# Reordering of the per-step work on the Pool, Activation, Vector and Tensor queues in the SSD group loop of the decoder layer

A Trainium2 kernel in raw Bass, reviewed for correctness before it was run.

## The reference

~~~python
import numpy as np
import jax
import jax.numpy as jnp
def _softmax(x, axis=-1):
    return jax.nn.softmax(x, axis=axis)
def _gelu(x):
    return jax.nn.gelu(x, approximate=True)
def _silu(x):
    return jax.nn.silu(x)
def _sigmoid(x):
    return jax.nn.sigmoid(x)
def _layernorm(x, axis=-1, eps=1e-05):
    m = jnp.mean(x, axis=axis, keepdims=True)
    v = jnp.var(x, axis=axis, keepdims=True)
    return (x - m) / jnp.sqrt(v + eps)
def _scatter_add(tgt, idx, src, axis=0):
    return tgt.at[idx].add(src)
def _segment_sum(src, seg, n):
    return jax.ops.segment_sum(src, seg, n)
kernel_name = 'mk_decoder_preln_d1_seqx_r8_ff43dc'
def setup_inputs(seed: int=0):
    np.random.seed(seed)
    _w = jnp.asarray
    def _rec_inputs():
        import jax
        import jax.numpy as jnp
        _rk = jax.random.key(seed)
        x = -0.000125 + 0.9999 * jax.random.normal(jax.random.fold_in(_rk, 1), (2, 256, 512), jnp.float32)
        _lenS = 256 - jax.random.randint(jax.random.fold_in(_rk, 7), (2,), 0, max(1, 256 // 4) + 1, jnp.int32)
        _lenS2 = 512 - jax.random.randint(jax.random.fold_in(_rk, 8), (2,), 0, max(1, 512 // 4) + 1, jnp.int32)
        _ctx_4096P = jax.random.normal(jax.random.fold_in(_rk, 11), (2, 16, 512), jnp.float32)
        _ctx_4096c = jax.random.dirichlet(jax.random.fold_in(_rk, 511), 0.3 * jnp.ones((16,), jnp.float32), (2, 512))
        _ctx_4096t = jnp.einsum('bsk,bkd->bsd', _ctx_4096c, _ctx_4096P)
        _ctx_4096t = _ctx_4096t * jax.lax.rsqrt(jnp.mean(jnp.square(_ctx_4096t)) + 1e-12) * 0.953939
        ctx_4096 = -5.72187e-05 + 0.999849 * (_ctx_4096t + 0.3 * jax.random.normal(jax.random.fold_in(_rk, 611), (2, 512, 512), jnp.float32))
        return (x, ctx_4096)
    x, ctx_4096 = _rec_inputs()
    def _L0_attn_setup():
        import jax, jax.numpy as jnp
        import numpy as np
        H_M, P_M, G_M, N_M, K_CONV, CHUNK = (128, 64, 8, 128, 4, 128)
        D_MODEL = 512
        D_INNER = H_M * P_M
        CONV_DIM = D_INNER + 2 * G_M * N_M
        PROJ_DIM = D_INNER + CONV_DIM + H_M
        EPS = 1e-05
        def segsum(x):
            l = x.shape[-1]
            xe = jnp.broadcast_to(x[..., None], x.shape + (l,))
            m1 = jnp.tril(jnp.ones((l, l), dtype=bool), -1)
            s = jnp.cumsum(jnp.where(m1, xe, 0.0), axis=-2)
            m2 = jnp.tril(jnp.ones((l, l), dtype=bool), 0)
            return jnp.where(m2, s, -jnp.inf)
        def causal_conv(x, w, bconv):
            k = w.shape[1]
            s = x.shape[1]
            xp = jnp.pad(x, ((0, 0), (k - 1, 0), (0, 0)))
            y = sum((xp[:, i:i + s, :] * w[:, i] for i in range(k)))
            return y + bconv
        key = jax.random.key(seed)
        ks = jax.random.split(key, 8)
        B_, S = (1, 256)
        sc = 0.02
        return {'x': jax.random.normal(ks[0], (B_, S, D_MODEL), dtype=jnp.float32), 'norm_w': jnp.ones((D_MODEL,), dtype=jnp.float32), 'in_proj_w': jax.random.normal(ks[1], (PROJ_DIM, D_MODEL), dtype=jnp.float32) * sc, 'conv_w': jax.random.normal(ks[2], (CONV_DIM, K_CONV), dtype=jnp.float32) * 0.2, 'conv_b': jnp.zeros((CONV_DIM,), dtype=jnp.float32), 'dt_bias': jax.random.uniform(ks[3], (H_M,), dtype=jnp.float32) * 0.1, 'A_log': jnp.log(1.0 + 15.0 * jax.random.uniform(ks[4], (H_M,), dtype=jnp.float32)), 'Dp': jnp.ones((H_M,), dtype=jnp.float32), 'gnorm_w': jnp.ones((D_INNER,), dtype=jnp.float32), 'out_proj_w': jax.random.normal(ks[5], (D_MODEL, D_INNER), dtype=jnp.float32) * sc}
    _L0_attn_all = _L0_attn_setup()
    _L0_attn_in = {k: v for k, v in _L0_attn_all.items() if k in ('norm_w', 'in_proj_w', 'conv_w', 'conv_b', 'dt_bias', 'A_log', 'Dp', 'gnorm_w', 'out_proj_w')}
    del _L0_attn_all
    def _L0_xattn_setup():
        import jax, jax.numpy as jnp
        import numpy as np
        QMIN = 0.0
        QMAX = 255.0
        def fake_quant(x, scale, zp):
            s = scale.reshape(())
            z = zp.reshape(())
            q = jnp.clip(jnp.round(x / s + z), QMIN, QMAX)
            return (q - z) * s
        key = jax.random.key(seed)
        k1, k2 = jax.random.split(key)
        B, M, K, N = (4, 256, 512, 512)
        x1 = jax.random.normal(k1, (B, M, K), dtype=jnp.float32)
        x2 = jax.random.normal(k2, (B, K, N), dtype=jnp.float32)
        x1_scale = jnp.full((1,), 8.0 / 255.0, dtype=jnp.float32)
        x1_zp = jnp.full((1,), 128.0, dtype=jnp.float32)
        x2_scale = jnp.full((1,), 8.0 / 255.0, dtype=jnp.float32)
        x2_zp = jnp.full((1,), 128.0, dtype=jnp.float32)
        return {'x1': x1, 'x2': x2, 'x1_scale': x1_scale, 'x1_zp': x1_zp, 'x2_scale': x2_scale, 'x2_zp': x2_zp}
    _L0_xattn_all = _L0_xattn_setup()
    _L0_xattn_in = {k: v for k, v in _L0_xattn_all.items() if k in ('x1_scale', 'x1_zp', 'x2_scale', 'x2_zp')}
    del _L0_xattn_all
    def _L0_ffn_setup():
        import jax, jax.numpy as jnp
        import numpy as np
        B, L, H, Dh, M = (4, 256, 16, 32, 128)
        D = H * Dh
        key = jax.random.key(seed)
        kx, ku, kd, kp = jax.random.split(key, 4)
        x = jax.random.normal(kx, (B, L, D), dtype=jnp.float32)
        up = jax.random.normal(ku, (H, Dh, M), dtype=jnp.float32)
        down = jax.random.normal(kd, (H, M, Dh), dtype=jnp.float32)
        perm = jax.random.permutation(kp, D)
        return {'x': x, 'up': up, 'down': down, 'perm': perm}
    _L0_ffn_all = _L0_ffn_setup()
    _L0_ffn_in = {k: v for k, v in _L0_ffn_all.items() if k in ('up', 'down', 'perm')}
    del _L0_ffn_all
    return {'x': x, 'ctx_4096': ctx_4096, 'L0_attn_norm_w': _L0_attn_in['norm_w'], 'L0_attn_in_proj_w': _L0_attn_in['in_proj_w'], 'L0_attn_conv_w': _L0_attn_in['conv_w'], 'L0_attn_conv_b': _L0_attn_in['conv_b'], 'L0_attn_dt_bias': _L0_attn_in['dt_bias'], 'L0_attn_A_log': _L0_attn_in['A_log'], 'L0_attn_Dp': _L0_attn_in['Dp'], 'L0_attn_gnorm_w': _L0_attn_in['gnorm_w'], 'L0_attn_out_proj_w': _L0_attn_in['out_proj_w'], 'L0_xattn_x1_scale': _L0_xattn_in['x1_scale'], 'L0_xattn_x1_zp': _L0_xattn_in['x1_zp'], 'L0_xattn_x2_scale': _L0_xattn_in['x2_scale'], 'L0_xattn_x2_zp': _L0_xattn_in['x2_zp'], 'L0_ffn_up': _L0_ffn_in['up'], 'L0_ffn_down': _L0_ffn_in['down'], 'L0_ffn_perm': _L0_ffn_in['perm']}
def reference(x, ctx_4096, L0_attn_norm_w, L0_attn_in_proj_w, L0_attn_conv_w, L0_attn_conv_b, L0_attn_dt_bias, L0_attn_A_log, L0_attn_Dp, L0_attn_gnorm_w, L0_attn_out_proj_w, L0_xattn_x1_scale, L0_xattn_x1_zp, L0_xattn_x2_scale, L0_xattn_x2_zp, L0_ffn_up, L0_ffn_down, L0_ffn_perm):
    import jax
    import jax.numpy as jnp
    def _L0_attn_ref(x, norm_w, in_proj_w, conv_w, conv_b, dt_bias, A_log, Dp, gnorm_w, out_proj_w):
        import jax, jax.numpy as jnp
        import numpy as np
        H_M, P_M, G_M, N_M, K_CONV, CHUNK = (128, 64, 8, 128, 4, 128)
        D_MODEL = 512
        D_INNER = H_M * P_M
        CONV_DIM = D_INNER + 2 * G_M * N_M
        PROJ_DIM = D_INNER + CONV_DIM + H_M
        EPS = 1e-05
        def segsum(x):
            l = x.shape[-1]
            xe = jnp.broadcast_to(x[..., None], x.shape + (l,))
            m1 = jnp.tril(jnp.ones((l, l), dtype=bool), -1)
            s = jnp.cumsum(jnp.where(m1, xe, 0.0), axis=-2)
            m2 = jnp.tril(jnp.ones((l, l), dtype=bool), 0)
            return jnp.where(m2, s, -jnp.inf)
        def causal_conv(x, w, bconv):
            k = w.shape[1]
            s = x.shape[1]
            xp = jnp.pad(x, ((0, 0), (k - 1, 0), (0, 0)))
            y = sum((xp[:, i:i + s, :] * w[:, i] for i in range(k)))
            return y + bconv
        b, s, _ = x.shape
        residual = x
        h = x * jax.lax.rsqrt(jnp.mean(x * x, axis=-1, keepdims=True) + EPS) * norm_w
        proj = jnp.einsum('bsd,od->bso', h, in_proj_w)
        gate = proj[..., :D_INNER]
        hBC = proj[..., D_INNER:D_INNER + CONV_DIM]
        dt = proj[..., D_INNER + CONV_DIM:]
        hBC = jax.nn.silu(causal_conv(hBC, conv_w, conv_b))
        hid = hBC[..., :D_INNER].reshape(b, s, H_M, P_M)
        B = hBC[..., D_INNER:D_INNER + G_M * N_M].reshape(b, s, G_M, N_M)
        C = hBC[..., D_INNER + G_M * N_M:].reshape(b, s, G_M, N_M)
        dt = jax.nn.softplus(dt + dt_bias)
        A = -jnp.exp(A_log)
        pad = -s % CHUNK
        D_res = Dp[None, None, :, None] * hid
        hid_dt = hid * dt[..., None]
        A_full = A[None, None, :] * dt
        def padseq(t):
            return jnp.pad(t, [(0, 0), (0, pad)] + [(0, 0)] * (t.ndim - 2))
        hid_dt, A_full, Bp, Cp = (padseq(hid_dt), padseq(A_full), padseq(B), padseq(C))
        S = s + pad
        c, l = (S // CHUNK, CHUNK)
        hc = hid_dt.reshape(b, c, l, H_M, P_M)
        Ac = A_full.reshape(b, c, l, H_M).transpose(0, 3, 1, 2)
        rep = H_M // G_M
        Bh = jnp.repeat(Bp.reshape(b, c, l, G_M, N_M), rep, axis=3)
        Ch = jnp.repeat(Cp.reshape(b, c, l, G_M, N_M), rep, axis=3)
        A_cs = jnp.cumsum(Ac, axis=-1)
        L = jnp.exp(segsum(Ac))
        M = jnp.einsum('bcihn,bcjhn->bcijh', Ch, Bh) * jnp.transpose(L, (0, 2, 3, 4, 1))
        Y_diag = jnp.einsum('bcijh,bcjhp->bcihp', M, hc)
        decay_states = jnp.exp(A_cs[..., -1:] - A_cs)
        states = jnp.einsum('bclhn,bhcl,bclhp->bchpn', Bh, decay_states, hc)
        A_last = jnp.pad(A_cs[..., -1], ((0, 0), (0, 0), (1, 0)))
        decay_chunk = jnp.exp(segsum(A_last))
        states_cat = jnp.concatenate([jnp.zeros_like(states[:, :1]), states], axis=1)
        prev_states = jnp.einsum('bhij,bjhpn->bihpn', decay_chunk, states_cat)[:, :-1]
        Y_off = jnp.einsum('bclhn,bchpn,bhcl->bclhp', Ch, prev_states, jnp.exp(A_cs))
        y = (Y_diag + Y_off).reshape(b, S, H_M, P_M)[:, :s] + D_res
        y = y.reshape(b, s, D_INNER)
        yg = y * jax.nn.silu(gate)
        gsz = D_INNER // G_M
        ygr = yg.reshape(b, s, G_M, gsz)
        ygr = ygr * jax.lax.rsqrt(jnp.mean(ygr * ygr, axis=-1, keepdims=True) + EPS)
        y = ygr.reshape(b, s, D_INNER) * gnorm_w
        out = jnp.einsum('bsd,od->bso', y, out_proj_w)
        return residual + out
    def _L0_xattn_ref(x1, x2, x1_scale, x1_zp, x2_scale, x2_zp):
        import jax, jax.numpy as jnp
        import numpy as np
        QMIN = 0.0
        QMAX = 255.0
        def fake_quant(x, scale, zp):
            s = scale.reshape(())
            z = zp.reshape(())
            q = jnp.clip(jnp.round(x / s + z), QMIN, QMAX)
            return (q - z) * s
        q1 = fake_quant(x1, x1_scale, x1_zp)
        q2 = fake_quant(x2, x2_scale, x2_zp)
        return jnp.matmul(q1, q2)
    def _L0_ffn_ref(x, up, down, perm):
        import jax, jax.numpy as jnp
        import numpy as np
        B, L, H, Dh, M = (4, 256, 16, 32, 128)
        D = H * Dh
        b, l, Dm = x.shape
        h, d = (up.shape[0], up.shape[1])
        unperm = jnp.argsort(perm)
        t = x.reshape(b * l, Dm)
        t = t[:, perm]
        t = t.reshape(b * l, h, d)
        t = jnp.einsum('bhd,hdm->bhm', t, up)
        t = jax.nn.gelu(t, approximate=False)
        t = jnp.einsum('bhm,hmd->bhd', t, down)
        t = t.reshape(b * l, h * d)
        t = t[:, unperm]
        out = t.reshape(b, l, Dm)
        return out
    x = x + _L0_attn_ref(_layernorm(x, axis=-1), L0_attn_norm_w, L0_attn_in_proj_w, L0_attn_conv_w, L0_attn_conv_b, L0_attn_dt_bias, L0_attn_A_log, L0_attn_Dp, L0_attn_gnorm_w, L0_attn_out_proj_w)
    x = x + _L0_xattn_ref(_layernorm(x, axis=-1), ctx_4096, L0_xattn_x1_scale, L0_xattn_x1_zp, L0_xattn_x2_scale, L0_xattn_x2_zp)
    x = x + _L0_ffn_ref(_layernorm(x, axis=-1), L0_ffn_up, L0_ffn_down, L0_ffn_perm)
    return x
_drawn_inputs = setup_inputs
def setup_inputs(seed=0):
    import zlib
    import numpy as np
    out = dict(_drawn_inputs(seed))
    spreads = {'L0_attn_norm_w': (1.0, 0.2),
     'L0_attn_conv_b': (0.0, 0.1),
     'L0_attn_Dp': (1.0, 0.2),
     'L0_attn_gnorm_w': (1.0, 0.2)}
    factors = {}
    for name, (base, spread) in spreads.items():
        noise = np.random.default_rng([zlib.crc32(name.encode()), seed]).standard_normal(out[name].shape)
        drawn = base * np.exp(spread * noise) if base else spread * noise
        out[name] = jnp.asarray(drawn.astype(out[name].dtype))
    for name, factor in factors.items():
        out[name] = (out[name] * factor).astype(out[name].dtype)
    return out
~~~

## The kernel before

This version passed the check below.

Parts that the change does not touch are left out, as marked.

~~~python
from contextlib import ExitStack
import concourse.bass as bass
from concourse import mybir
F32 = mybir.dt.float32
F32R = mybir.dt.float32r
BF16 = mybir.dt.bfloat16
I32 = mybir.dt.int32
ALU = mybir.AluOpType
ACT = mybir.ActivationFunctionType
P = 128
BATCH, SEQ, D = 2, 256, 512
TOK = BATCH * SEQ
TT = TOK // P
DK = D // P
GROUPS, HEADS, HD = 8, 128, 64
GH = HEADS // GROUPS
INNER = HEADS * HD
GC = INNER // GROUPS
CT = GC // P
STEPS = GROUPS * CT
TAPS = 4
PAR = TAPS + 1
NIN = 2 + 2 * CT
NCONV = 2 + CT
LEAD = 2
EPS = 1e-5
W_RING, RAW_RING = 6, 6
WO_RING, RAWO_RING = 4, 2
E_RING = 4
MASKED = -1e30
CTX = 512
FH, FD, FM = 16, 32, 128
MAGIC = 1.5 * 2.0 ** 23
B_STEP, C_STEP = 3, 5
def wait(eng, sem, value):
    if isinstance(value, int) and value <= 0:
        return
# ... lines 38 to 51 left out
def param_slot(tile):
    return {"B": 0, "C": 1}.get(tile[0], 2 + tile[1])
def lagged(n, t, lag):
    return (n, t - lag) if t >= lag else (n - 1, t - lag + CT)
def before_start(n, t):
    return isinstance(n, int) and n < 0
def decoder_layer(nc, x, ctx_in, w_in, w_dt, w_out, conv_first, conv_par, norm_w, dt_bias, a_log, d_skip,
                  gnorm, quant, up, down, perm, perm_by_part, out):
    acs_dram = nc.dram_tensor("acs_rows", [HEADS, 3, BATCH, P], F32, kind="Internal").ap()
    with ExitStack() as ctx:
        def sb(name, shape, dt=F32):
            return ctx.enter_context(nc.sbuf_tensor(name, shape, dt))
        def psum(name, shape):
            return ctx.enter_context(nc.psum_tensor(name, shape, F32))
        def sem(name):
            return ctx.enter_context(nc.semaphore(name))
# ... lines 68 to 160 left out
        s_zhi = sem("z_hi_done")
        s_zlo = sem("z_lo_done")
        s_sq = sem("square_done")
        s_sqs = sem("square_sum_done")
# ... lines 165 to 276 left out
        def _(sp):
# ... lines 278 to 287 left out
            def load_in(n, tile):
                j = tile_index(n, tile)
                wait(sp, s_lo, j - RAW_RING + 1)
                sp.dma_start(raw[:, w_slot(n, tile), :], w_in[bass.ds(j, 1), :, :].rearrange("a p c -> (a p) c"))\
                  .then_inc(s_raw[w_slot(n, tile)], 16)
            def load_out(m, q):
                wait(sp, s_olo, CT * m + q - RAWO_RING + 1)
                sp.dma_start(rawo[:, q % RAWO_RING, :], w_out[bass.ds(CT * m + q, 1), :, :]
                             .rearrange("a p c -> (a p) c")).then_inc(s_rawo[q % RAWO_RING], 16)
            def load_rows(m, q):
                u = CT * m + q
                wait(sp, s_y, u - E_RING + 1)
                row = acs_dram[bass.ds(2 * u, 2), :, :, :].rearrange("h k b i -> (h k b i)")
                sp.dma_start(e[:, q % E_RING, :, :, :, :].rearrange("p h k b i -> p (h k b i)"),
                             row.partition_broadcast(P)).then_inc(s_rows[q % E_RING], 16)
            def load_context(c):
                wait(sp, s_q2, c - 1)
                sp.dma_start(craw[:, c % 2, :], ctx_in[c // DK, (c % DK) * P:(c % DK + 1) * P, :])\
                  .then_inc(s_ctx[c % 2], 16)
            def step(n, t):
                if not (is_first(n) and t < 2) and not (is_last(n) and t == CT - 1):
                    load_rows(*((n, t + 1) if t + 1 < CT else (n + 1, 0)))
                ahead = (n, t + 2) if t + 2 < CT else (n + 1, t + 2 - CT)
                if not (is_last(n) and t + 2 >= CT):
                    for tile in step_tiles(*ahead):
                        load_in(ahead[0], tile)
                if is_first(n):
# ... lines 315 to 329 left out
                    if t < 3:
                        return
                load_out(*lagged(n, t, 1))
            for tile in step_tiles(0, 0) + step_tiles(0, 1):
                load_in(0, tile)
# ... lines 335 to 352 left out
        def _(pool):
# ... lines 354 to 373 left out
            def split(j, slot):
                pool.wait_ge(s_hi, j + 1)
                wait(pool, s_in, j - W_RING + 1)
                pool.tensor_tensor(w_lo[:, slot, :], raw[:, slot, :], w_hi[:, slot, :].bitcast(F32),
                                   ALU.subtract).then_inc(s_lo, 1)
            def split_in(n, tile):
                split(tile_index(n, tile), w_slot(n, tile))
            def split_out(m, q):
                u = CT * m + q
                pool.wait_ge(s_ohi, u + 1)
                wait(pool, s_ou, u - WO_RING + 1)
                pool.tensor_tensor(wo_lo[:, q % WO_RING, :], rawo[:, q % RAWO_RING, :],
                                   wo_hi[:, q % WO_RING, :].bitcast(F32), ALU.subtract).then_inc(s_olo, 1)
            def rows_arrived(m, q):
                pool.wait_ge(s_rows[q % E_RING], 16 * (CT // E_RING * m + q // E_RING + 1))
            def mask_rows(m, q):
                for k in (0, 2):
                    d = e[:, q % E_RING, :, k, :, :]
                    last = pool.affine_select(out=d, in_=d, compare_op=ALU.is_ge, fill=MASKED, base=0,
                                              pattern=[[0, 2], [0, BATCH], [1, P]], channel_multiplier=-1)
                last.then_inc(s_msk, 1)
            def decays_off(m, q):
                u = CT * m + q
                pool.wait_ge(s_exp, 2 * u + 1)
                if q == 0:
                    pool.wait_ge(s_gm, 2 * m + 2)
                o = e[:, q % E_RING, :, 1, :, :].rearrange("p h b i -> p h (b i)")
                pool.tensor_tensor(o, o, gm[:, 1, :, :].rearrange("p b i -> p (b i)").unsqueeze(1)
                                   .broadcast_to([P, 2, BATCH * P]), ALU.mult).then_inc(s_mb, 1)
            def add_square(m, q):
                pool.wait_ge(s_sq, CT * m + q + 1)
                if q > 1:
                    pool.wait_ge(s_sqs, (CT - 1) * m + q - 1)
                pool.tensor_tensor(sqsum[:, :], sqsum[:, :], sq[:, :], ALU.add).then_inc(s_sqs, 1)
            def group_rms(m):
                pool.wait_ge(s_ms, m + 1)
                pool.tensor_tensor(rgrp[:, :], ssum[:, :], half[:, 0, :], ALU.pow).then_inc(s_r, 1)
            def context(c):
                pool.wait_ge(s_ctx[c % 2], 16 * (c // 2 + 1))
                if c == 0:
                    pool.wait_ge(s_qd, 1)
                a = craw[:, c % 2, :]
                pool.tensor_scalar(a, a, qd[:, 1:2], qs[:, 3:4], ALU.mult, ALU.add).then_inc(s_cs, 1)
                pool.wait_ge(s_cs, c + 1)
                pool.tensor_scalar(a, a, 0.0, 255.0, ALU.max, ALU.min).then_inc(s_cc, 1)
                pool.wait_ge(s_cc, c + 1)
                pool.tensor_scalar(q2[:, c, :], a, MAGIC, -(MAGIC + 128.0), ALU.add, ALU.add).then_inc(s_q2, 1)
            def start_residual(k):
                pool.wait_ge(s_u, k + 1)
                pool.tensor_tensor(res[:, k, :], res[:, k, :], u_in[:, k, :], ALU.add).then_inc(s_res, 1)
            def step(n, t):
                if t == 2 and not is_first(n):
                    group_rms(n - 1)
                ahead = (n, t + 1) if t + 1 < CT else (n + 1, 0)
                tiles = [] if is_last(n) and t + 1 == CT else step_tiles(*ahead)
                lead = is_first(n) and t < 3
                if tiles:
                    split_in(ahead[0], tiles[0])
                m, q = lagged(n, t, 2)
                if q and not lead:
                    add_square(m, q)
                if tiles:
                    split_in(ahead[0], tiles[1])
                if is_first(n) and t == 2:
                    rows_arrived(0, 0)
                    mask_rows(0, 0)
                    rows_arrived(0, 1)
                    mask_rows(0, 1)
                    decays_off(0, 0)
                if not (is_first(n) and t < 2):
                    decays_off(*lagged(n, t, 1))
                    rows_arrived(n, t)
                    split_out(m, q)
                    mask_rows(n, t)
                if len(tiles) > 2:
                    split_in(ahead[0], tiles[2])
                if is_first(n):
                    if t == 0:
                        for k in range(TT):
                            start_residual(k)
                    context(t)
            for j in range(2):
                split(j, j)
            for tile in step_tiles(0, 0):
                split_in(0, tile)
            for t in range(CT):
                step(0, t)
            with pool.Fori(1, GROUPS - 1) as n:
                for t in range(CT):
                    step(n, t)
            for t in range(CT):
                step(GROUPS - 1, t)
            last_m = GROUPS - 1
            add_square(last_m, CT - 2)
            split_out(last_m, CT - 2)
            decays_off(last_m, CT - 1)
            split_out(last_m, CT - 1)
            add_square(last_m, CT - 1)
            pool.wait_ge(s_iota, 2)
            pool.wait_ge(s_pk, 2)
            pool.wait_ge(s_in, LEAD + NIN * GROUPS - 2)
            for k in range(DK):
                pool.tensor_scalar(take[:, k, :], perm_row[:, :], dcol[:, k:k + 1], None, ALU.is_equal)\
                    .then_inc(s_tp, 1)
                pool.tensor_scalar(put[:, k, :], iota_row[:, :], perm_col[:, k:k + 1], None, ALU.is_equal)\
                    .then_inc(s_tp, 1)
            group_rms(last_m)
            for k, tiles in enumerate((slice(0, 2), slice(2, 4), slice(0, 2), slice(2, 4))):
                pool.wait_ge(s_ev, k + 1)
                pool.tensor_tensor(rstd[:, tiles], rstd[:, tiles], half[:, 0, tiles], ALU.pow).then_inc(s_ep, 1)
            pool.wait_ge(s_ep, 4)
            for j in range(4):
                r = slice(FD * j, FD * (j + 1))
                pool.wait_ge(s_uph, j + 1)
                pool.tensor_tensor(up_lo[r, :, j, :], up_raw[r, :, :], up_hi[r, :, j, :].bitcast(F32),
                                   ALU.subtract).then_inc(s_upl, 1)
        @block.scalar
        def _(act):
            def cast(j, slot, loaded):
                act.wait_ge(s_raw[slot], loaded)
                wait(act, s_in, j - W_RING + 1)
                act.activation(w_hi[:, slot, :], raw[:, slot, :], ACT.Copy).then_inc(s_hi, 1)
            def cast_in(n, tile):
                cast(tile_index(n, tile), w_slot(n, tile), raw_count(n, tile))
            def cast_out(m, q):
                act.wait_ge(s_rawo[q % RAWO_RING], (CT // RAWO_RING * 16) * m + 16 * (q // RAWO_RING + 1))
                wait(act, s_ou, CT * m + q - WO_RING + 1)
                act.activation(wo_hi[:, q % WO_RING, :], rawo[:, q % RAWO_RING, :], ACT.Copy).then_inc(s_ohi, 1)
            def tap0(n, tile):
# ... lines 503 to 505 left out
                if tile[0] == "h":
                    wait(act, s_z1, CT * n + tile[1] - 3)
                else:
                    act.wait_ge(s_sc, 2 * n + 2)
# ... lines 510 to 512 left out
            def tanh_of(c, order, dst):
                act.wait_ge(s_taps, c + 1)
                wait(act, s_conv, c - 1)
                act.activation(th[:, order % 2, :], dst, ACT.Tanh, scale=0.5).then_inc(s_cth, 1)
            def conv_tanh(n, tile):
                tanh_of(conv_index(n, tile), conv_order(n, tile), conv_dst(tile))
            def gate_tanh(m, q):
                act.wait_ge(s_in, tile_index(m, ("g", q)) + 1)
                wait(act, s_gate, CT * m + q)
                act.activation(gth[:, :], in_bank(m, ("g", q)), ACT.Tanh, scale=0.5).then_inc(s_gth, 1)
            def exps(m, q):
                u = CT * m + q
                act.wait_ge(s_msk, u + 1)
                if q == 0:
                    act.wait_ge(s_curg, 2 * m + 2)
                for late in (0, 1):
                    for hh in range(2):
                        for b in range(BATCH):
                            h = 2 * q + hh
                            a = e[:, q % E_RING, hh, 2, b, :] if late else e[:, q % E_RING, hh, 0:2, b, :]
                            last = act.activation(a, a, ACT.Exp, bias=nag[:, 2 * b + late, h:h + 1])
                    last.then_inc(s_exp, 1)
            def z_high_and_square(m, q):
                u = CT * m + q
                act.wait_ge(s_z, u + 1)
                wait(act, s_ou, u - 3)
                act.activation(z_hi[:, q % 4, :], z[:, q % 2, :], ACT.Copy,
                               scale=curs[:, CT + q:CT + q + 1]).then_inc(s_zhi, 1)
                if q == 0:
                    wait(act, s_ss, m)
                else:
                    wait(act, s_sqs, (CT - 1) * m + q - 1)
                act.activation(sqsum[:, :] if q == 0 else sq[:, :], z[:, q % 2, :], ACT.Square).then_inc(s_sq, 1)
            def dt_exp():
                act.wait_ge(s_dtv, 1)
                act.activation(sp_e, sp_a, ACT.Exp, scale=-1.0).then_inc(s_dta, 1)
            def dt_log():
                act.wait_ge(s_dtv, 2)
                act.activation(sp_l, sp_w, ACT.Ln).then_inc(s_dta, 1)
                act.preload_act_table(ACT.Exp)
                act.wait_ge(s_dta, 2)
                act.activation(sp_r, sp_l, ACT.Exp, scale=-1.0).then_inc(s_dta, 1)
            def step(n, t):
                ahead = (n, t + 1) if t + 1 < CT else (n + 1, 0)
                tiles = [] if is_last(n) and t + 1 == CT else step_tiles(*ahead)
                extra = {B_STEP + 1: ("B", B_STEP), C_STEP + 1: ("C", C_STEP)}.get(t)
                extra = None if is_last(n) else extra
                lead = is_first(n) and t < 3
                m, q = lagged(n, t, 2)
                if not (is_first(n) and t == 0):
                    gate_tanh(*lagged(n, t, 1))
                if tiles:
                    cast_in(ahead[0], tiles[0])
                if extra:
                    tap0(n, extra)
                if not lead:
                    z_high_and_square(m, q)
                if tiles:
                    cast_in(ahead[0], tiles[1])
                tap0(n, ("h", t))
                if extra:
                    conv_tanh(n, extra)
                if not lead:
                    exps(*lagged(n, t, 1))
                conv_tanh(n, ("h", t))
                if is_first(n) and t == 2:
                    exps(0, 0)
                    exps(0, 1)
                    z_high_and_square(0, 0)
                if not (is_first(n) and t < 2):
                    cast_out(m, q)
                if len(tiles) > 2:
                    cast_in(ahead[0], tiles[2])
            act.wait_ge(s_wdt, 16)
            act.activation(wo_hi[:, dt_slot, :], wdt_raw, ACT.Copy).then_inc(s_pa, 1)
            act.wait_ge(s_par, 16 * 8)
            act.activation(hcol[:, 2:3], hcol[:, 1:2], ACT.Exp).then_inc(s_pa, 1)
            cast(0, 0, 16)
            act.wait_ge(s_nT, TT)
            for k in range(DK):
                act.activation(h_hi[:, k, :], ps_o[:, k, :], ACT.Copy, scale=nw[:, k:k + 1]).then_inc(s_nhi, 1)
            cast(1, 1, 16)
            cast_in(0, ("h", 0))
            dt_exp()
            act.wait_ge(s_in, 1)
            act.activation(bc[:, 0, :], ps_in[:, 0, :], ACT.Identity, scale=conv0[:, 3:4], bias=conv0[:, 4:5])\
               .then_inc(s_tap0, 1)
            cast_in(0, ("g", 0))
            dt_log()
            act.wait_ge(s_in, 2)
            act.activation(bc[:, 1, :], ps_in[:, 1, :], ACT.Identity, scale=conv0[:, PAR + 3:PAR + 4],
                           bias=conv0[:, PAR + 4:PAR + 5]).then_inc(s_tap0, 1)
            for c in range(2):
                tanh_of(c, c, bc[:, c, :])
            for t in range(CT):
                step(0, t)
            with act.Fori(1, GROUPS - 1) as n:
                for t in range(CT):
                    step(n, t)
            for t in range(CT):
                step(GROUPS - 1, t)
            last_m = GROUPS - 1
            gate_tanh(last_m, CT - 1)
            z_high_and_square(last_m, CT - 2)
            exps(last_m, CT - 1)
            cast_out(last_m, CT - 2)
            cast_out(last_m, CT - 1)
            z_high_and_square(last_m, CT - 1)
            act.preload_act_table(ACT.Gelu)
            for t in range(TT):
                act.wait_ge(s_aff, t // 2 + 1)
                act.activation(e1[:, t, :], res[:, t, :], ACT.Identity, scale=qa[:, t:t + 1],
                               bias=qb[:, t:t + 1]).then_inc(s_x1, 1)
# ... lines 626 to 650 left out
        def _(dve):
# ... lines 652 to 746 left out
                taps_of(conv_index(n, tile), conv_dst(tile), in_bank(n, tile), curc, param_slot(tile) * PAR)
            def conv_silu(n, tile):
                silu_of(conv_index(n, tile), conv_order(n, tile), conv_dst(tile))
            def gated(m, q):
                dve.wait_ge(s_gth, CT * m + q + 1)
                dve.scalar_tensor_tensor(gate[:, q % 4, :], gth[:, :], 1.0, in_bank(m, ("g", q)), ALU.add, ALU.mult)\
                   .then_inc(s_gate, 1)
            def turned(m, q):
                u = CT * m + q
                dve.wait_ge(s_t, u + 1)
                wait(dve, s_y, u - 1)
                dve.tensor_tensor(
                    hdt[:, q % 2, :, :].rearrange("p c (h d) -> p c h d", h=2),
                    ps_t[:, :].rearrange("p (c h d) -> p c h d", c=TT, h=2),
                    dtg[:, :, 2 * q:2 * q + 2].unsqueeze(3).broadcast_to([P, TT, 2, HD]),
                    ALU.mult).then_inc(s_tf, 1)
            def masked_scores(n):
                wait(dve, s_mb, CT * n)
                dve.wait_ge(s_sc, 2 * n + 1)
                src = ps_t[:, :].rearrange("p (b i) -> p b i", b=BATCH)
                dve.tensor_scalar(gm[:, 0:2, :, :].rearrange("p k b i -> p b k i"),
                                  src.rearrange("p b (k i) -> p b k i", k=2), 0.25, None, ALU.mult).then_inc(s_gm, 1)
                dve.wait_ge(s_sc, 2 * n + 2)
                dve.tensor_scalar(gm[:, 2, :, :].rearrange("p b i -> p (b i)"), ps_y[:, 0:BATCH * P], 0.25, None,
                                  ALU.mult).then_inc(s_gm, 1)
            def decays_diagonal(m, q):
                u = CT * m + q
                dve.wait_ge(s_exp, 2 * u + 2)
                if q == 0:
                    dve.wait_ge(s_gm, 2 * m + 2)
                a = e[:, q % E_RING, :, 0::2, :, :].rearrange("p h k b i -> p h k (b i)")
                g = gm[:, 0::2, :, :].rearrange("p k b i -> p k (b i)").unsqueeze(1)\
                    .broadcast_to([P, 2, 2, BATCH * P])
                dve.tensor_tensor(a, a, g, ALU.mult).then_inc(s_ma, 1)
            def conv_params(n):
                wait(dve, s_tap0, LEAD + NCONV * n)
                dve.tensor_copy(curc[:, :], convp[:, bass.ds(n, 1), :].rearrange("p a c -> p (a c)"))\
                   .then_inc(s_curc, 1)
                dve.wait_ge(s_curc, n + 2)
            def group_params(n):
                wait(dve, s_exp, 2 * CT * n)
                wait(dve, s_tf, CT * n)
                dve.tensor_copy(dtg[:, :, :], dtT[:, :, bass.ds(n * GH, GH)]).then_inc(s_curg, 1)
                dve.tensor_copy(nag[:, :, :], naT[:, :, bass.ds(n * GH, GH)]).then_inc(s_curg, 1)
                dve.wait_ge(s_curg, 2 * n + 2)
            def ssd_params(m):
                wait(dve, s_zhi, CT * m)
                dve.tensor_copy(curs[:, :], skipgn[:, bass.ds(m, 1), :].rearrange("p a c -> p (a c)"))\
                   .then_inc(s_curs, 1)
                dve.wait_ge(s_curs, m + 1)
            def skip_and_gate(m, q):
                u = CT * m + q
                dve.wait_ge(s_y, u + 1)
                wait(dve, s_sq, u - 1)
                dve.scalar_tensor_tensor(z[:, q % 2, :], hid[:, q % 4, :], curs[:, q:q + 1], ps_y[:, :],
                                         ALU.mult, ALU.add).then_inc(s_z1, 1)
                dve.wait_ge(s_z1, u + 1)
                dve.tensor_tensor(z[:, q % 2, :], z[:, q % 2, :], gate[:, q % 4, :], ALU.mult).then_inc(s_z, 1)
            def z_low(m, q):
                u = CT * m + q
                dve.wait_ge(s_zhi, u + 1)
                wait(dve, s_ou, u - 3)
                dve.scalar_tensor_tensor(z_lo[:, q % 4, :], z[:, q % 2, :], curs[:, CT + q:CT + q + 1],
                                         z_hi[:, q % 4, :].bitcast(F32), ALU.mult, ALU.subtract).then_inc(s_zlo, 1)
            def mean_square(m):
                dve.wait_ge(s_ss, m + 1)
                dve.tensor_scalar(ssum[:, :], ps_t[:, 0:TT], 1.0 / (4 * GC), EPS, ALU.mult, ALU.add)\
                   .then_inc(s_ms, 1)
            def add_output(t):
                dve.scalar_tensor_tensor(res[:, t, :], out_bank(t), rgrp[:, t:t + 1], res[:, t, :],
                                         ALU.mult, ALU.add).then_inc(s_of, 1)
            def step(n, t):
                extra = {B_STEP + 1: ("B", B_STEP), C_STEP + 1: ("C", C_STEP)}.get(t)
                extra = None if is_last(n) else extra
                lead = is_first(n) and t < 3
                m, q = lagged(n, t, 2)
                if t == 0:
                    conv_params(n)
                if t == 2:
                    if not is_first(n):
                        mean_square(n - 1)
                    ssd_params(n)
                if not lead:
                    skip_and_gate(m, q)
                if not (is_first(n) and t == 0):
                    gated(*lagged(n, t, 1))
                if extra:
                    taps(n, extra)
                if not lead:
                    z_low(m, q)
                taps(n, ("h", t))
                if extra:
                    conv_silu(n, extra)
                if not lead:
                    turned(*lagged(n, t, 1))
                conv_silu(n, ("h", t))
                if is_first(n) and t == 1:
                    dt_keep()
                    group_params(0)
                if is_first(n) and t == 2:
                    masked_scores(0)
                    turned(0, 0)
                    decays_diagonal(0, 0)
                    turned(0, 1)
                    decays_diagonal(0, 1)
                    skip_and_gate(0, 0)
                    z_low(0, 0)
                if not lead:
                    decays_diagonal(*lagged(n, t, 1))
                if t == 0 and not is_first(n):
                    group_params(n)
                    masked_scores(n)
                if t == 2 and not is_first(n):
                    dve.wait_ge(s_r, n)
                    dve.wait_ge(s_ou, CT * n)
                    for k in range(TT):
                        if is_first(n - 1):
                            dve.wait_ge(s_res, TT)
                        add_output(k)
            dve.tensor_copy(curc[:, 0:2 * PAR], conv0[:, :]).then_inc(s_curc, 1)
            dt_abs()
            taps_of(0, bc[:, 0, :], ps_in[:, 0, :], conv0, 0)
            dt_w()
            taps_of(1, bc[:, 1, :], ps_in[:, 1, :], conv0, PAR)
            dt_sum()
            for c in range(2):
                silu_of(c, c, bc[:, c, :])
            skip_params()
            quant_params()
            for t in range(CT):
                step(0, t)
            with dve.Fori(1, GROUPS - 1) as n:
                for t in range(CT):
                    step(n, t)
            for t in range(CT):
                step(GROUPS - 1, t)
            last_m = GROUPS - 1
            skip_and_gate(last_m, CT - 2)
            gated(last_m, CT - 1)
            turned(last_m, CT - 1)
            decays_diagonal(last_m, CT - 1)
            z_low(last_m, CT - 2)
            skip_and_gate(last_m, CT - 1)
            z_low(last_m, CT - 1)
            mean_square(last_m)
            def variance(tiles):
                dve.wait_ge(s_v, chain[0])
                for t in tiles:
                    dve.bn_aggr(mv[:, t, :], stats[:, t, :]).then_inc(s_v, 1)
                chain[0] += 2
                dve.wait_ge(s_v, chain[0])
                two = slice(tiles[0], tiles[0] + 2)
                dve.tensor_scalar(rstd[:, two], mv[:, two, 1], EPS, None, ALU.add).then_inc(s_ev, 1)
            def statistics(t):
                dve.bn_stats(stats[:, t, :], res[:, t, :]).then_inc(s_v, 1)
                chain[0] += 1
# ... lines 903 to 971 left out
        def _(pe):
# ... lines 973 to 1023 left out
            def turn(m, q):
                u = CT * m + q
                pe.wait_ge(s_conv, conv_index(m, ("h", q)) + 1)
                wait(pe, s_tf, u)
                if q == 0:
                    pe.wait_ge(s_gm, 2 * m + 1)
                if q == 1:
                    wait(pe, s_ms, m)
                for c in range(TT):
                    last = pe.transpose(ps_t[:, c * P:(c + 1) * P], hid[:, q % 4, c * P:(c + 1) * P], ident[:, :])
                last.then_inc(s_t, 1)
            def scores(n):
                pe.wait_ge(s_conv, LEAD + NCONV * n)
                wait(pe, s_tf, CT * n)
                if is_first(n):
                    pe.wait_ge(s_dtT, 2)
# ... lines 1040 to 1043 left out
                last.then_inc(s_sc, 1)
                wait(pe, s_z1, CT * n - 1)
                for b in range(BATCH):
                    at = b * SEQ + P
                    last = pe.matmul(ps_y[:, b * P:(b + 1) * P], bc[:, 0, at:at + P], bc[:, 1, at:at + P],
                                     start=True, stop=True)
                last.then_inc(s_sc, 1)
            def outputs(m, q):
                u = CT * m + q
                pe.wait_ge(s_tf, u + 1)
                pe.wait_ge(s_ma, u + 1)
                pe.wait_ge(s_mb, u + 1)
                wait(pe, s_z1, u)
                if q == CT - 1 and not is_last(m):
                    pe.wait_ge(s_gm, 2 * m + 4)
                if isinstance(u, int) and u == 0:
                    pe.wait_ge(s_gm, 2)
                for b in range(BATCH):
                    at = b * SEQ
                    for half_seq in range(2):
                        for hh in range(2):
                            rows_ = slice(HD * hh, HD * (hh + 1))
                            w = hdt[:, q % 2, 2 * b + half_seq, HD * hh:HD * (hh + 1)]
                            if half_seq == 0:
                                last = pe.matmul(ps_y[rows_, at:at + SEQ], w, e[:, q % E_RING, hh, 0:2, b, :],
                                                 start=True, stop=False, skip_group_check=True)
                            else:
                                last = pe.matmul(ps_y[rows_, at + P:at + SEQ], w, e[:, q % E_RING, hh, 2, b, :],
                                                 start=False, stop=True, skip_group_check=True)
                last.then_inc(s_y, 1)
            def token_sums(m):
                pe.wait_ge(s_sqs, (CT - 1) * (m + 1))
                pe.wait_ge(s_tf, min(CT * (m + 1) + 1, STEPS) if isinstance(m, int) else CT * (m + 1) + 1)
                for t in range(TT):
                    last = pe.matmul(ps_t[:, t:t + 1], sqsum[:, t * P:(t + 1) * P], ones[:, :],
                                     start=True, stop=True)
                last.then_inc(s_ss, 1)
            def out_tile(m, q):
                u = CT * m + q
                pe.wait_ge(s_zlo, u + 1)
                pe.wait_ge(s_olo, u + 1)
                if is_first(m) and q == 0:
                    pe.wait_ge(s_taps, conv_index(0, ("h", 2)) + 1)
                    pe.wait_ge(s_gate, 3)
                for t in range(TT):
                    cols = slice(t * P, (t + 1) * P)
                    if q == 0:
                        wait(pe, s_of, TT * m - TT + t + 1)
                    last = split3(out_bank(t), (z_hi[:, q % 4, cols], z_lo[:, q % 4, cols]),
                                  (wo_hi[:, q % WO_RING, :], wo_lo[:, q % WO_RING, :]), q == 0, q == CT - 1)
                    if is_last(m) and q == CT - 1 and t == 1:
                        last.then_inc(s_oin, 1)
                last.then_inc(s_ou, 1)
            def step(n, t):
                tiles = step_tiles(n, t)
                lead = is_first(n) and t < 3
                if t == 2 and not is_first(n):
                    token_sums(n - 1)
                if not lead:
                    outputs(*lagged(n, t, 2))
                project(n, tiles[0])
                if is_first(n) and t == 1:
                    dt_turn()
                if is_first(n) and t == 2:
                    scores(0)
                    turn(0, 0)
                if not lead:
                    turn(*lagged(n, t, 1))
                    if t == 0:
                        scores(n)
                    out_tile(*lagged(n, t, 3))
                for tile in tiles[1:]:
                    project(n, tile)
                if is_first(n) and t == 2:
                    turn(0, 1)
                    outputs(0, 0)
            project_tile(0, 0, ps_in[:, 0, :])
            project_tile(1, 1, ps_in[:, 1, :])
            for t in range(CT):
                step(0, t)
            with pe.Fori(1, GROUPS - 1) as n:
                for t in range(CT):
                    step(n, t)
            for t in range(CT):
                step(GROUPS - 1, t)
            last_m = GROUPS - 1
            outputs(last_m, CT - 2)
            turn(last_m, CT - 1)
            out_tile(last_m, CT - 3)
            pe.wait_ge(s_q2, BATCH * DK)
            pe.wait_ge(s_taps, LEAD + NCONV * GROUPS - 2)
            pe.wait_ge(s_gate, STEPS)
            for b in range(BATCH):
                for k in range(DK):
                    last = pe.matmul(ps_in[:, b, :], ones_b[:, :], q2[:, b * DK + k, :],
                                     start=(k == 0), stop=(k == DK - 1))
            last.then_inc(s_cq, 1)
            outputs(last_m, CT - 1)
            out_tile(last_m, CT - 2)
            token_sums(last_m)
            out_tile(last_m, CT - 1)
            pe.wait_ge(s_z1, STEPS)
            pe.wait_ge(s_ms, GROUPS)
            for t in range(TT):
                pe.wait_ge(s_q1, t + 1)
                for k in range(DK):
                    bank = (ps_t if k >= 2 else ps_y)[:, :].bitcast(BF16)
                    at = (k % 2) * TOK + t * P
                    last = pe.transpose(bank[:, at:at + P], q1[:, t, k * P:(k + 1) * P], ident_b[:, :])
            last.then_inc(s_q1t, 1)
            def product(t, ks):
                for k in ks:
                    last = pe.matmul(out_bank(t), q1T[:, k, t * P:(t + 1) * P], q2[:, (t // 2) * DK + k, :],
                                     start=(k == 0), stop=(k == DK - 1), skip_group_check=True)
                return last
            pe.wait_ge(s_q1a, 1)
            pe.wait_ge(s_of, TT * GROUPS)
            for t in range(TT):
                product(t, (0, 1))
# ... lines 1163 to 1218 left out
_INS = ["x", "ctx", "w_in", "w_dt", "w_out", "conv_first", "conv_par", "norm_w", "dt_bias", "a_log", "d_skip",
# ... lines 1220 to 1261 left out
def kernel(**inputs):
# ... lines 1263 to 1268 left out
    for name in _INS:
        a = np.ascontiguousarray(laid[name])
        arrays[f"in_{name}"] = a
        args.append(nc.dram_tensor(f"in_{name}", a.shape, mybir.dt.from_np(a.dtype), kind="ExternalInput").ap())
    args.append(nc.dram_tensor("out_x", (TOK, D), F32, kind="ExternalOutput").ap())
# ... lines 1274 to 1277 left out
~~~

## The change

Each step runs the lag-2 chain for an earlier head pair: the `ps_y` matmuls, the skip and gate, the hi/lo split of `z`, and its square sum. The change moves that chain behind the work of the current step. The projection, the taps and the `turn`/`turned` pair then no longer queue behind it on PE, DVE, ACT and Pool. `scores(n)` moves behind `outputs` and `out_tile`, and `ssd_params` gains a wait on `s_zlo` because `z_low` now runs later in its step.

~~~diff
--- before.py
+++ after.py
@@ -429,10 +429,8 @@
                 lead = is_first(n) and t < 3
                 if tiles:
                     split_in(ahead[0], tiles[0])
                 m, q = lagged(n, t, 2)
-                if q and not lead:
-                    add_square(m, q)
                 if tiles:
                     split_in(ahead[0], tiles[1])
                 if is_first(n) and t == 2:
                     rows_arrived(0, 0)
@@ -446,8 +444,10 @@
                     split_out(m, q)
                     mask_rows(n, t)
                 if len(tiles) > 2:
                     split_in(ahead[0], tiles[2])
+                if q and not lead:
+                    add_square(m, q)
                 if is_first(n):
                     if t == 0:
                         for k in range(TT):
                             start_residual(k)
@@ -564,18 +564,18 @@
                 if tiles:
                     cast_in(ahead[0], tiles[0])
                 if extra:
                     tap0(n, extra)
-                if not lead:
-                    z_high_and_square(m, q)
                 if tiles:
                     cast_in(ahead[0], tiles[1])
                 tap0(n, ("h", t))
                 if extra:
                     conv_tanh(n, extra)
                 if not lead:
                     exps(*lagged(n, t, 1))
                 conv_tanh(n, ("h", t))
+                if not lead:
+                    z_high_and_square(m, q)
                 if is_first(n) and t == 2:
                     exps(0, 0)
                     exps(0, 1)
                     z_high_and_square(0, 0)
@@ -790,8 +790,9 @@
                 dve.tensor_copy(nag[:, :, :], naT[:, :, bass.ds(n * GH, GH)]).then_inc(s_curg, 1)
                 dve.wait_ge(s_curg, 2 * n + 2)
             def ssd_params(m):
                 wait(dve, s_zhi, CT * m)
+                wait(dve, s_zlo, CT * m)
                 dve.tensor_copy(curs[:, :], skipgn[:, bass.ds(m, 1), :].rearrange("p a c -> p (a c)"))\
                    .then_inc(s_curs, 1)
                 dve.wait_ge(s_curs, m + 1)
             def skip_and_gate(m, q):
@@ -825,21 +826,18 @@
                 if t == 2:
                     if not is_first(n):
                         mean_square(n - 1)
                     ssd_params(n)
-                if not lead:
-                    skip_and_gate(m, q)
                 if not (is_first(n) and t == 0):
                     gated(*lagged(n, t, 1))
                 if extra:
                     taps(n, extra)
-                if not lead:
-                    z_low(m, q)
                 taps(n, ("h", t))
                 if extra:
                     conv_silu(n, extra)
                 if not lead:
                     turned(*lagged(n, t, 1))
+                    skip_and_gate(m, q)
                 conv_silu(n, ("h", t))
                 if is_first(n) and t == 1:
                     dt_keep()
                     group_params(0)
@@ -851,8 +849,9 @@
                     decays_diagonal(0, 1)
                     skip_and_gate(0, 0)
                     z_low(0, 0)
                 if not lead:
+                    z_low(m, q)
                     decays_diagonal(*lagged(n, t, 1))
                 if t == 0 and not is_first(n):
                     group_params(n)
                     masked_scores(n)
@@ -1098,21 +1097,20 @@
                 tiles = step_tiles(n, t)
                 lead = is_first(n) and t < 3
                 if t == 2 and not is_first(n):
                     token_sums(n - 1)
-                if not lead:
-                    outputs(*lagged(n, t, 2))
                 project(n, tiles[0])
                 if is_first(n) and t == 1:
                     dt_turn()
                 if is_first(n) and t == 2:
                     scores(0)
                     turn(0, 0)
                 if not lead:
                     turn(*lagged(n, t, 1))
-                    if t == 0:
-                        scores(n)
+                    outputs(*lagged(n, t, 2))
                     out_tile(*lagged(n, t, 3))
+                if t == 0 and not lead:
+                    scores(n)
                 for tile in tiles[1:]:
                     project(n, tile)
                 if is_first(n) and t == 2:
                     turn(0, 1)
~~~

## The check

The check is the build for the chip, then a run in the instruction-level simulator with its race detector on. The run must end, and the outputs must be finite and agree with the reference within bounds. The ways it can end:

A. it passes
B. a data race: two accesses to the same memory (SBUF, PSUM or DRAM) that nothing orders, a PSUM bank conflict among them
C. a semaphore race: a wait that different increments can meet, or an increment or clear that is not ordered with a wait and can change what the wait sees
D. deadlock or hang: instructions wait on each other for ever, whether the build finds the cycle, the simulator stops, or the run times out
E. NaN or inf turns up in an output or on the way
F. wrong values: finite, but they differ from the reference by more than the check allows
G. a read of memory that was never written or still holds another tile's data, or an access out of bounds
H. the build refuses the kernel: no space, an operand or instruction that the hardware rules do not allow, or a check of the builder such as low-precision accumulation
I. the chip stops the program with an error

## The review, before the run

Write g = 8n + t (CT = 8), so `lagged(…, k)` names u = g − k. No arithmetic changes. The risks are a cyclic wait, or an ordering that held only because of the old position.

**PE.** The step is now `project(h,g)`, `turn(g-1)`, `outputs(g-2)`, `out_tile(g-3)`, `scores(n)` at t = 0, then the other projections.
- `turn(g-1)` needs `s_conv` and `s_tf >= g-1`, both met in DVE step g-1.
- `outputs(g-2)` needs `s_ma`, `s_mb` and `s_tf` at g-1 and `s_z1 >= g-2`, all met in step g-1.
- `out_tile(g-3)` needs `s_zlo` and `s_olo` at g-2, also met in step g-1.

**`ps_y` at a group boundary.** `outputs(n-1,6)` still precedes `scores(n)`. The second half of `scores(n)` waits for `s_z1 >= 8n-1`, which `skip_and_gate(n-1,6)` raises in DVE step (n,0), ahead of `masked_scores(n)`. `outputs(n-1,7)` then waits for `s_gm >= 2n+2`. There is no cycle and no bank overlap.

**`ps_t`.** The order is `turn(n-1,7)`, `scores(n)` (`s_tf >= 8n`), `turn(n,0)` (`s_gm >= 2n+1`), `token_sums(n-1)` (`s_tf >= 8n+1`), `turn(n,1)` (`s_ms >= n`). This is unchanged and every link is an explicit wait.

**`hdt`, two slots.** `turned(g-1)` now runs before `skip_and_gate(g-2)`, so it loses that op's wait on `s_y`. Its own `wait(dve, s_y, u - 1)` means `outputs(g-3)` is finished, and that was the last reader of the slot.

**`z`, two slots.** `skip_and_gate(u)` waits for `s_sq >= u-1`, so ACT has finished with u-2. `z_low(u-2)` is covered through `s_zlo`: `out_tile(u-2)` in PE step u+1 precedes `outputs(u)` in step u+2, which raises `s_y`.

**`gate`, four slots.** `gated(g-1)` and `skip_and_gate(g-2)` use different slots. The waits inside the taps and silu work separate a write from its later read.

**`curs`.** `z_low(n-1,7)` now sits near the end of step (n,1), close to the rewrite in step (n,2). The new `wait(dve, s_zlo, CT * m)` closes this. By then `z_low` has run for u = 0…8n-1, so the count is exactly 8n. For n = 0 the helper skips the wait, so DVE cannot block on itself.

**ACT and `hid`.** `tap0(h,g)` now comes before `z_high_and_square(g-2)`. Its own `wait(act, s_z1, CT * n + tile[1] - 3)` protects the four-slot `hid` ring. `z_high_and_square(g-2)` follows `conv_tanh(h,g)`, which needs `taps(h,g)`, and that comes earlier on DVE. `z_low` follows `conv_silu(h,g)`, so the two engines agree on order.

**Pool, `sq` and `sqsum`.** `add_square(g-2)` now follows `split_out(g-2)`, which already waits for `cast_out(g-2)`, an ACT instruction later than the square. No new blocking arises. There are seven adds per group, so `s_sqs` reaches 7n after step (n,1). `token_sums(n-1)` asks for 7n in PE step (n,2), and `square(n,0)` waits for `s_ss >= n`. At q = 1 the add waits for `s_sq >= 8m+2`, which covers the ACT write of `sqsum`.

**Start and tail.** The lead-in bodies at t < 3 are untouched. Step (0,3) needs `turned(0,1)`, `s_ma` and `s_mb` at 2, and `s_gate >= 3`; the last comes from the first DVE op of that step. `scores` keeps the same effective condition, with `scores(0)` still the special case. The tail starts with u = 61 finished, as before.

**DMA.** `load_rows` still waits for `outputs(u-4)`, so the `e` ring stays safe.

**Least trusted.** The bodies of `project` and the head of `tap0` are not shown. If `project` got its `ps_in` bank from the earlier `outputs` waits, or `tap0` got `curc` from the earlier `s_z` wait, a race would open. The opening steps run both functions before any `outputs` or `z_high_and_square` exists. Also, `project(h,4)`, if its bank was held by the B tile, would need `taps(B)` of DVE step 4, which `outputs` never implied. Explicit waits are therefore very likely.

Shapes, dtypes, operands and allocations do not change.

Chances: A 88%, B 5%, C 1%, D 4%, E 0.5%, F 0.5%, G 0.5%, H 0.3%, I 0.2%.

Forecast: A

## The result

The version passed the check. It also gave the right result on a Trainium2 chip.

## An earlier try

An earlier version of this change failed with a data race:

~~~text
RaceCondition: Single-core race (core 0)
WRITE(curs) without proper synchronization with prior op READ(curs) which is DVE instruction #169, but this WRITE is only synchronized with DVE instructions through #167.
Prior Instruction I-2783 : DVE TensorScalarPtr wait:S[wo_used]>=R[DVE_tmp_2780] out=[dt.float32r@z_lo_set+1536:[[2048, 128], [1, 512]]] in=[dt.float32@z_set+512:[[1024, 128], [1, 512]], dt.float32@curs_set+15:[[16, 128], [1, 1]], dt.float32@z_hi_set+1536:[[2048, 128], [1, 512]]] op0=AluOpType.mult reverse0=False op1=AluOpType.subtract reverse1=False apply_transpose=False is_tensor_scalar_addr=False is_scalar_tensor_tensor=True is_tensor_tensor_scan=False negate_second_output=False  update:S[z_lo_done]++1
Current Instruction I-2794 : DVE TensorCopy out=[dt.float32@curs_set:[[16, 128], [1, 16]]] in=[dt.float32@skipgn_set:R[DVE_tmp_2795][[128, 128], [1, 16]]]  update:S[ssd_params]++1
~~~

From that version to this one:

~~~diff
--- before.py
+++ after.py
@@ -785,18 +785,19 @@
                 dve.wait_ge(s_curc, n + 2)
             def group_params(n):
                 wait(dve, s_exp, 2 * CT * n)
                 wait(dve, s_tf, CT * n)
                 dve.tensor_copy(dtg[:, :, :], dtT[:, :, bass.ds(n * GH, GH)]).then_inc(s_curg, 1)
                 dve.tensor_copy(nag[:, :, :], naT[:, :, bass.ds(n * GH, GH)]).then_inc(s_curg, 1)
                 dve.wait_ge(s_curg, 2 * n + 2)
             def ssd_params(m):
                 wait(dve, s_zhi, CT * m)
+                wait(dve, s_zlo, CT * m)
                 dve.tensor_copy(curs[:, :], skipgn[:, bass.ds(m, 1), :].rearrange("p a c -> p (a c)"))\
                    .then_inc(s_curs, 1)
                 dve.wait_ge(s_curs, m + 1)
             def skip_and_gate(m, q):
                 u = CT * m + q
                 dve.wait_ge(s_y, u + 1)
                 wait(dve, s_sq, u - 1)
                 dve.scalar_tensor_tensor(z[:, q % 2, :], hid[:, q % 4, :], curs[:, q:q + 1], ps_y[:, :],
                                          ALU.mult, ALU.add).then_inc(s_z1, 1)
~~~

## Which parts matter

Each of these was run through the same check:

- the change without its part at lines 433 to 434 (from `if q and not lead:`) of the kernel before: failed with a data race ("RaceCondition: Single-core race (core 0) / READ(sqsum) without proper synchronization with prior op WRITE(sqsum) which is Pool instruction #50, but this READ is only synchronized with Pool instructions through #47. / Prior Instruction I-646 :  PL TensorTensor wait:S[square_done]>=2 out=[dt.float32@sqsum_set:[[512, 128], [1, 512]]] in=[dt.float32@sqsum_set:[[512, 128], [1, 512]], dt.float32@sq_set:[[512, 128], [1, 512]]] op=AluOpType.add  update:S[square_sum_done]++1")
- the change without its part at lines 450 to 569 (from `if is_first(n):`) of the kernel before: deadlocked ("DeadlockException: Deadlock detected! / simulate(): machine quiescent with 10 timeline(s) still parked — deadlock: /   core 0 I-126: parked on SemWait { wait: SyncWait { sync_type: semaphore, id: 123, ant_name: Some("wo_lo_done"), wait_mode: sem_ge_imm, wait_value: Some(2), wait_reg: None }, receive_overhead_ns: 0 }")
- the change without its part at lines 578 to 794 (from `if is_first(n) and t == 2:`) of the kernel before: deadlocked ("DeadlockException: Deadlock detected! / simulate(): machine quiescent with 19 timeline(s) still parked — deadlock: /   core 0 I-128: parked on SemWait { wait: SyncWait { sync_type: semaphore, id: 140, ant_name: Some("y_ready"), wait_mode: sem_ge_imm, wait_value: Some(3), wait_reg: None }, receive_overhead_ns: 0 }")

## Why

In the checked run the race detector found no moved call whose order had been lost, and no queue blocked. Below, u counts head pairs, CT = 8, and step g works on u = g down to g - 3.

**`curs`.** `z_low(n-1,7)` reads `curs` late in DVE step (n,1), and `ssd_params(n)` rewrites it in step (n,2). The order comes from `wait(dve, s_zlo, CT * m)`: by then `z_low` has run for u = 0…8n-1, so the count is exactly 8n. The earlier try without this line failed on that pair. Its prior read is at `curs_set+15` and its output at `z_lo_set+1536`, so CT + q = 15 and q = 7. `wait(dve, s_zhi, CT * m)` reports ACT's read of `curs`, not the one in `z_low`.

The old order had a visible cover. `mean_square(n-1)` waits for `token_sums(n-1)`, which waits for `s_tf >= 8n+1`, met by `turned(n,0)`. In the old step `z_low(n-1,7)` stood before `turned(n,0)`; now it stands after. Whether the detector used this chain is not printed.

**ACT against DVE.** On DVE, `skip_and_gate(g-2)` now follows `taps(n, ("h", t))`. On ACT, `z_high_and_square` therefore has to follow `tap0(n, ("h", t))`, and it does.

The run without lines 450 to 569 kept the early `z_high_and_square`, ran the late one too, and had no `add_square` in the steps. In ACT step (0,3) the early call stands before `tap0(h,3)` and needs `s_z >= 2`. On DVE, `taps(h,3)` stands before `skip_and_gate(0,1)`, which raises `s_z` to 2. ACT thus waits for a DVE op behind `taps(h,3)`, and `taps(h,3)` needs the tap that ACT has not issued. The wait inside `taps` is in lines left out, so that link is inferred.

The printed `wo_lo_done` wait at 2 fits. Pool's `decays_off(0,2)`, which needs `exps(0,2)`, stands before `split_out(0,1)`, so `s_olo` stays at 1. The missing adds would have stopped ACT only at u = 2, after `cast_out(0,1)`.

**The `z_hi` producer.** The run without lines 578 to 794 kept only the lead-in call `z_high_and_square(0, 0)` in the steps and had no `s_zlo` wait. On DVE, `z_low(0,1)` stands before `decays_diagonal(0,2)` and waits for `s_zhi >= 2`, which no call left in the steps raises. `s_ma` stays at 2, `outputs(0,2)` never starts, and `s_y` stays at 2. The printed `y_ready` wait at 3 has the value of `load_rows(0,6)`: 6 - 4 + 1.

**`sqsum`.** The run without lines 433 to 434 had `add_square` twice per step. The prior write waits for `square_done>=2`, so it is `add_square(0,1)`. Its second copy has no `s_sqs` wait, because of `if q > 1:`. The racing read is not printed, but that copy is the next read in code order. With one add per step, q = 1 follows ACT's write through `s_sq >= 8m+2`.

**`ps_y`.** On PE, `outputs(n-1,6)` stands before `scores(n)`, whose second half waits for `s_z1 >= 8n-1`. That count comes from `skip_and_gate(n-1,6)`, which needs those outputs. With `scores(n)` left right after `turn`, ahead of the moved `outputs`, PE would wait for work behind itself (not run).

**`hdt`.** `turned(g-1)` now precedes `skip_and_gate(g-2)`. Its own `wait(dve, s_y, u - 1)` still puts it after `outputs(g-3)`, the last reader of the slot.

**Not settled.** Two of the part-out runs doubled a call and two lacked one, so none tests a single move alone. Pool's add left early, with ACT's square late, was not run. The bodies of `project`, `taps_of` and `silu_of` are left out, and no run isolates the waits in them.

## On a chip

This version also gave the right result on a Trainium2 chip, so nothing remains open for that run; one run does not show that every timing is safe. The PSUM page of the Trainium skill says that colliding reads can return wrong data even without the error near the edge of the overlap, so the order on `ps_y` and `ps_t` rests on the waits in the code. Whether the earlier try's `curs` overwrite would have shown on a chip is not shown by any run or page: the VectorE page measures a stale read after a write on that engine, not a write after a read.

## The review in hindsight

The forecast was right. One deciding step was the `curs` paragraph: it saw that `z_low(n-1,7)` had come "close to the rewrite in step (n,2)", named the new wait as the closure and counted it to exactly 8n. The earlier try failed on that very pair.

The other was matching the engines' order: `z_high_and_square` after `conv_tanh`, `z_low` after `conv_silu`, "so the two engines agree on order". One deadlocked run broke that match by keeping ACT's early call. The other had no call in the steps after `z_high_and_square(0, 0)`, so it shows that `z_low` needs its producer and does not test the order.

One small weakness is real. For `gate` it wrote that "The waits inside the taps and silu work separate a write from its later read", but those bodies are left out, so this was assumed where other items quote a wait or a count. The closing paragraph admits the same gap for `project` and `tap0`, but not for this item.

## What to carry to other kernels

When a call moves within a step, list the later waits that used to cover its reads, and check for each whether the call now stands behind the instruction that the wait reports. For the race detector, a later write on the same engine still needs a wait that reports, directly or through another engine's waits, the moved reader or a compute instruction behind it, or an explicit drain: here `s_zhi` counted ACT's reader, and `s_zlo` counts the moved `z_low`. When a producer moves behind other work on one engine, move its consumers on the other engines behind the matching work too, or the two queues can wait for each other.
